# Two transformer layers: causal flow attention, softmax attention, FP4 gated feed-forward

A Trainium2 kernel in Tile, and a series of changes to it. Each change is traced through the code, then its result is given.

The kernel runs each sequence in groups of 512 rows through three Python generators: `linear_attention`, then `dense` one period later (two `ffn` passes whose weights stream through `w_ff`), then `attention_and_fp4` once a sequence's groups are done. In each period `merged` interleaves the pieces of the running generators by (done + 0.5)/share, and then drains whatever is left. Matmuls go to six one-bank `mm` tiles and transposes to two `tr` tiles; the vector and scalar engines evacuate, and with GpSimd they normalise and quantise into the shared tags `t256` (9 slots) and `t512` (13 slots). Dependencies between instructions follow the order in which the code emits them. A tile waits for a slot of its tag, and tiles of a tag are first written in code order.

## The inputs

The reference program's inputs, by name, type and shape:

~~~text
L0_attn_inputs: float32 [8, 1024, 256]
L0_attn_attn_mask: bool [256, 256]
L0_attn_Wq: float32 [256, 256]
L0_attn_bq: float32 [256]
L0_attn_Wk: float32 [256, 256]
L0_attn_bk: float32 [256]
L0_attn_Wv: float32 [256, 256]
L0_attn_bv: float32 [256]
L0_attn_Wo: float32 [256, 256]
L0_attn_bo: float32 [256]
L0_attn_ln1_g: float32 [256]
L0_attn_ln1_b: float32 [256]
L0_attn_W1: float32 [256, 1024]
L0_attn_b1: float32 [1024]
L0_attn_W2: float32 [1024, 256]
L0_attn_b2: float32 [256]
L0_attn_ln2_g: float32 [256]
L0_attn_ln2_b: float32 [256]
L0_ffn_w1: float32 [256, 1024]
L0_ffn_b1: float32 [1024]
L0_ffn_w2: float32 [1024, 256]
L0_ffn_b2: float32 [256]
L1_attn_W_qkv: float32 [768, 256]
L1_attn_b_qkv: float32 [768]
L1_ffn_w_gate: float32 [704, 256]
L1_ffn_w_up: float32 [704, 256]
L1_ffn_w_down: float32 [256, 704]
~~~

## The kernel

This version passes the check below.

~~~python
from contextlib import ExitStack
import concourse.bass as bass
import concourse.tile as tile
from concourse import mybir
from concourse._compat import with_exitstack
from concourse.masks import make_block_diagonal, make_identity, make_upper_triangular
F32 = mybir.dt.float32
I32 = mybir.dt.int32
BF16 = mybir.dt.bfloat16
AF = mybir.ActivationFunctionType
ALU = mybir.AluOpType
AX = mybir.AxisListType
P = 128
D = 256
H = 16
DH = D // H
FF = 1024
NF = FF // P
INTER = 704
V_PADS = 6
W_FF = 5
QB = 16
G = 4
GT = G * P
LN_EPS = 1e-5
ATT_EPS = 1e-6
INTER_TILES = [(t * P, min(P, INTER - t * P)) for t in range((INTER + P - 1) // P)]
@with_exitstack
def block_stack_kernel(ctx: ExitStack, tc: tile.TileContext, a: dict, out: bass.AP):
    nc = tc.nc
    x_dram = a["L0_attn_inputs"]
    B, L, _ = x_dram.shape
    NCH = L // P
    NG = NCH // G
    const = ctx.enter_context(tc.tile_pool(name="const", bufs=1))
    big = ctx.enter_context(tc.tile_pool(name="big", bufs=1))
    wk = ctx.enter_context(tc.tile_pool(name="wk", bufs=2))
    sm = ctx.enter_context(tc.tile_pool(name="sm", bufs=4))
    hbm = ctx.enter_context(tc.tile_pool(name="hbm", bufs=1, space=bass.MemoryType.DRAM))
    ps = ctx.enter_context(tc.tile_pool(name="ps", bufs=6, space=bass.MemoryType.PSUM))
    pt = ctx.enter_context(tc.tile_pool(name="pt", bufs=2, space=bass.MemoryType.PSUM))
    def mm_bank():
        bank = ps.tile([P, 512], F32, tag="mm", name="mm")
        return bank
    def t256(name):
        t = wk.tile([P, D], F32, tag="t256", name=name, bufs=9)
        return t
    def t512(name):
        t = wk.tile([P, 512], F32, tag="t512", name=name, bufs=13)
        return t
    def t704(name):
        t = wk.tile([P, INTER], F32, tag="t704", name=name, bufs=3)
        return t
    def kept(shape, name, bufs):
        t = big.tile(shape, F32, tag=name, name=name, bufs=bufs)
        return t
    def small(shape, name, bufs=4):
        t = sm.tile(shape, F32, tag=name, name=name, bufs=bufs)
        return t
    def load_row(name, width):
        t = const.tile([P, width], F32, tag=f"b_{name}", name=f"b_{name}")
        nc.sync.dma_start(out=t, in_=a[name].partition_broadcast(P))
        return t
    def load_tiles(name, width, kt):
        t = const.tile([P, kt, width], F32, tag=f"w_{name}", name=f"w_{name}")
        nc.sync.dma_start(out=t, in_=a[name].rearrange("(k p) n -> p k n", p=P))
        return t
    def load_cols(name, n):
        t = const.tile([P, n], F32, tag=f"c_{name}", name=f"c_{name}")
        nc.sync.dma_start(out=t, in_=a[name])
        return t
    ident = const.tile([P, P], F32, name="ident")
    make_identity(nc, ident)
    triu = const.tile([P, P], F32, name="triu")
    make_upper_triangular(nc, triu)
    bdiag = const.tile([P, P], F32, name="bdiag")
    make_block_diagonal(nc, bdiag, DH)
    parity = const.tile([P, 2], F32, name="parity")
    nc.vector.tensor_reduce(
        parity, bdiag.rearrange("p (g e d) -> p e g d", e=2, d=DH), AX.XY, ALU.max
    )
    neghalf = const.tile([P, 1], F32, name="neghalf")
    nc.vector.memset(neghalf, -0.5)
    one = const.tile([P, 1], F32, name="one")
    nc.vector.memset(one, 1.0)
    hsum = const.tile([P, 4, 32], F32, name="hsum")
    nc.vector.memset(hsum, 0.0)
    for b in range(4):
        nc.vector.tensor_copy(
            hsum[:, b, 8 * b : 8 * b + 8], bdiag.rearrange("p (h d) -> p h d", d=DH)[:, :, 0]
        )
    pos_i = const.tile([P, P], I32, name="pos_i")
    for t in range(G):
        nc.gpsimd.iota(
            pos_i[32 * t : 32 * t + 32, :], pattern=[[1, P]], base=t * P + 1, channel_multiplier=0
        )
    pos = const.tile([P, P], F32, name="pos")
    nc.vector.tensor_copy(pos, pos_i)
    rpos = const.tile([P, NG, P], F32, name="rpos")
    for g in range(NG):
        nc.vector.tensor_scalar(rpos[:, g, :], pos, float(g * GT), None, ALU.add)
    nc.vector.reciprocal(rpos, rpos)
    row_i = const.tile([P, 1], I32, name="row_i")
    nc.gpsimd.iota(row_i, pattern=[[0, 1]], base=0, channel_multiplier=1)
    nc.vector.tensor_scalar(row_i, row_i, 16, None, ALU.bitwise_and)
    src = const.tile([P, 1], F32, name="src")
    nc.vector.tensor_copy(src, row_i)
    nc.vector.tensor_scalar(src, src, 1.0 / 16.0, None, ALU.mult)
    sink = const.tile([P, 1], F32, name="sink")
    nc.vector.tensor_scalar(sink, src, -1.0, 1.0, ALU.mult, ALU.add)
    sign = const.tile([P, 1], F32, name="sign")
    nc.vector.tensor_scalar(sign, src, 2.0, -1.0, ALU.mult, ALU.add)
    upper = const.tile([P, 1], F32, name="upper")
    nc.vector.tensor_scalar(upper, sink, 3e38, 1.0, ALU.mult, ALU.add)
    lower = const.tile([P, 1], F32, name="lower")
    nc.vector.tensor_scalar(lower, upper, -1.0, None, ALU.mult)
    same = const.tile([P, G, 32], F32, name="same")
    nc.vector.tensor_reduce(
        same[:, 0, :], ident.rearrange("p (t r) -> p r t", r=32), AX.X, ALU.add
    )
    front = const.tile([P, G, 32], F32, name="front")
    nc.vector.memset(front, 0.0)
    for t in range(1, G):
        nc.vector.tensor_copy(same[:, t, :], same[:, 0, :])
        nc.vector.tensor_copy(front[: 32 * t, t, :], same[: 32 * t, 0, :])
    v_pads = []
    for i in range(V_PADS):
        v = const.tile([P, H, 32], F32, name=f"v_pad{i}")
        nc.gpsimd.memset(v, 0.0)
        v_pads.append(v)
    def load_x(s, g):
        xg = kept([P, G, D], "xg", 2)
        nc.sync.dma_start(
            out=xg,
            in_=x_dram[s, g * GT : (g + 1) * GT, :].rearrange("(c p) d -> p c d", p=P),
        )
        return xg
    x_next = load_x(0, 0)
    wqkv = const.tile([P, 2, 3 * D], F32, name="wqkv")
    bqk1 = const.tile([P, 4], F32, name="bqk1")
    for i, n in enumerate("qkv"):
        nc.sync.dma_start(
            out=wqkv[:, :, i * D : (i + 1) * D],
            in_=a[f"L0_attn_W{n}"].rearrange("(k p) n -> p k n", p=P),
        )
        if n != "v":
            nc.sync.dma_start(
                out=bqk1[:, 2 * i : 2 * i + 2],
                in_=a[f"L0_attn_b{n}"].rearrange("(k p) -> p k", p=P),
            )
    bv1 = load_row("L0_attn_bv", D)
    wo = load_tiles("L0_attn_Wo", D, 2)
    bo = load_row("L0_attn_bo", D)
    ln1g, ln1b = load_row("L0_attn_ln1_g", D), load_row("L0_attn_ln1_b", D)
    b1 = load_cols("L0_attn_b1", NF)
    b2 = load_row("L0_attn_b2", D)
    ln2g, ln2b = load_row("L0_attn_ln2_g", D), load_row("L0_attn_ln2_b", D)
    fb1 = load_cols("L0_ffn_b1", NF)
    fb2 = load_row("L0_ffn_b2", D)
    wv3 = const.tile([P, 2, D], F32, name="wv3")
    nc.sync.dma_start(
        out=wv3, in_=a["L1_attn_W_qkv"][:, 2 * D :].rearrange("(k p) n -> p k n", p=P)
    )
    bsm = load_cols("L1_attn_b_qk", 4)
    bsv = load_row("L1_attn_b_v", D)
    wqk = const.tile([P, 2, D], F32, name="wqk")
    bqk = const.tile([P, 2], F32, name="bqk")
    wgT = const.tile([P, 2, INTER], F32, name="wgT")
    wuT = const.tile([P, 2, INTER], F32, name="wuT")
    wdT = const.tile([P, len(INTER_TILES), D], F32, name="wdT")
    def ln_stats(src):
        st = small([P, 6], "ln_st")
        nc.vector.bn_stats(st, src)
        mv = small([P, 2], "ln_mv")
        nc.vector.bn_aggr(mv, st)
        ve = small([P, 1], "ln_ve")
        nc.gpsimd.tensor_scalar(ve, mv[:, 1:2], LN_EPS, 1.0, ALU.add, ALU.mult)
        rstd = small([P, 1], "ln_rstd")
        nc.gpsimd.tensor_tensor(rstd, ve, neghalf, ALU.pow)
        return mv[:, 0:1], rstd
    def layernorm(dst, src):
        mean, rstd = ln_stats(src)
        nc.vector.tensor_scalar(dst, src, mean, rstd, ALU.subtract, ALU.mult)
    def layernorm_affine(dst, src, gain, shift):
        mean, rstd = ln_stats(src)
        nc.vector.scalar_tensor_tensor(src, src, mean, gain, ALU.subtract, ALU.mult)
        nc.vector.scalar_tensor_tensor(dst, src, rstd, shift, ALU.mult, ALU.add)
    def transposed(dst, srcs, copy):
        bank = pt.tile([P, 4, P], F32, tag="tr", name="tr")
        for i, src in enumerate(srcs):
            nc.tensor.transpose(bank[:, i, :], src, ident)
        copy(dst, bank[:, : len(srcs), :])
    def halves(t):
        return [t[:, 0:P], t[:, P : 2 * P]]
    def two(t):
        return t.rearrange("p (k t) -> p k t", k=2)
    def ffn(inT, wa, ba, func, wb, finish):
        acc = None
        before = None
        for f in range(NF + 1):
            hidden = None
            if f < NF:
                w = big.tile([P, 2 * D], F32, tag="w_ff", name="w_ff", bufs=W_FF)
                cols = slice(f * P, (f + 1) * P)
                nc.sync.dma_start(
                    out=two(w[:, :D]), in_=a[wa][:, cols].rearrange("(k p) n -> p k n", p=P)
                )
                nc.sync.dma_start(out=w[:, D:], in_=a[wb][cols, :])
                bank = mm_bank()
                for k in range(2):
                    nc.tensor.matmul(
                        bank,
                        lhsT=w[:, k * P : (k + 1) * P],
                        rhs=inT[:, k, :],
                        start=k == 0,
                        stop=k == 1,
                    )
                hidden = t512("hidden"), w
                nc.scalar.activation(hidden[0], bank, func, bias=ba[:, f : f + 1])
            if before is not None:
                h, w = before
                acc = acc or [mm_bank(), mm_bank()]
                for c in range(G):
                    half = c % 2
                    nc.tensor.matmul(
                        acc[c // 2][:, half * D : (half + 1) * D],
                        lhsT=h[:, c * P : (c + 1) * P],
                        rhs=w[:, D:],
                        start=f == 1 and half == 0,
                        stop=f == NF,
                        skip_group_check=True,
                    )
            before = hidden
            yield
        for c in range(G):
            half = c % 2
            finish(c, acc[c // 2][:, half * D : (half + 1) * D])
            yield
    def blocks(t, width):
        return t[:, :width].rearrange("p (b e) -> p b e", e=QB)
    def wide(v, rows, nb):
        return v.unsqueeze(2).to_broadcast([rows, nb, QB])
    def fp4_exact(src, dst, rows, width, temp):
        nb = width // QB
        src, dst = src[:rows, :width], dst[:rows, :width]
        amax = small([P, D // QB], "q_amax", 2)[:rows, :nb]
        nc.vector.tensor_reduce(
            amax, blocks(src, width), AX.X, ALU.max, apply_absolute_value=True
        )
        s = small([P, D // QB], "q_s", 2)[:rows, :nb]
        r = small([P, D // QB], "q_r", 2)[:rows, :nb]
        nc.vector.tensor_scalar(s, amax, 1.0 / 6.0, None, ALU.mult)
        nc.vector.scalar_tensor_tensor(r, s, -4.0, amax, ALU.mult, ALU.add)
        nc.vector.scalar_tensor_tensor(r, s, -2.0, r, ALU.mult, ALU.add)
        nc.vector.scalar_tensor_tensor(s, r, 1.0 / 6.0, s, ALU.mult, ALU.add)
        nc.vector.tensor_scalar(s, s, 1e-12, None, ALU.max)
        mag = temp("q_mag")[:rows, :width]
        nc.scalar.activation(mag, src, AF.Abs)
        nc.scalar.activation(src, src, AF.Sign)
        lo = temp("q_lo")[:rows, :width]
        hi = temp("q_hi")[:rows, :width]
        over = temp("q_over")[:rows, :width]
        def above(dst_, mid):
            nc.vector.scalar_tensor_tensor(
                blocks(dst_, width), wide(s, rows, nb), mid, blocks(mag, width), ALU.mult, ALU.is_lt
            )
        def add_above(acc, mid):
            above(over, mid)
            nc.vector.tensor_tensor(acc, acc, over, ALU.add)
        above(hi, 5.0)
        nc.vector.tensor_scalar(hi, hi, 2.0, None, ALU.mult)
        above(lo, 0.25)
        for mid in (3.5, 2.5):
            add_above(hi, mid)
        for mid in (0.75, 1.25, 1.75):
            add_above(lo, mid)
        nc.vector.scalar_tensor_tensor(lo, hi, 2.0, lo, ALU.mult, ALU.add)
        nc.vector.tensor_scalar(s, s, 0.5, None, ALU.mult)
        nc.vector.tensor_tensor(blocks(lo, width), blocks(lo, width), wide(s, rows, nb), ALU.mult)
        nc.gpsimd.tensor_tensor(dst, lo, src, ALU.mult)
    def fp4(src, width):
        nb = width // QB
        src = src[:, :width]
        amax = small([P, INTER // QB], "x_amax", 2)[:, :nb]
        nc.vector.tensor_reduce(
            amax, blocks(src, width), AX.X, ALU.max, apply_absolute_value=True
        )
        sc = small([P, INTER // QB], "x_s", 2)[:, :nb]
        nc.vector.tensor_scalar(sc, amax, 1.0 / 6.0, 1e-12, ALU.mult, ALU.max)
        rc = small([P, INTER // QB], "x_r", 2)[:, :nb]
        nc.vector.reciprocal(rc, sc)
        nc.vector.scalar_tensor_tensor(
            blocks(src, width), blocks(src, width), 1.0 - 2.0**-23, wide(rc, P, nb), ALU.mult, ALU.mult
        )
        c = wk.tile([P, INTER], BF16, tag="q_c", name="q_c", bufs=2)[:, :width]
        nc.scalar.activation(c, src, AF.Square, scale=(2.0**22 / 6.0) ** 0.5)
        nc.vector.tensor_scalar(c, c, 2.0**22 * 4.0 / 3.0, None, ALU.add)
        nc.vector.tensor_tensor(src, src, c, ALU.add)
        nc.vector.tensor_tensor(src, src, c, ALU.subtract)
        nc.vector.tensor_tensor(blocks(src, width), blocks(src, width), wide(sc, P, nb), ALU.mult)
    def fp4_weights():
        pieces = []
        for name, dstT in (("L1_ffn_w_gate", wgT), ("L1_ffn_w_up", wuT)):
            for r0, rows in INTER_TILES:
                raw = t256("w_raw")
                nc.sync.dma_start(out=raw[:rows, :], in_=a[name][r0 : r0 + rows, :])
                quant = t256("w_quant")
                fp4_exact(raw, quant, rows, D, t256)
                pieces.append(
                    [
                        (dstT[:, k, r0 : r0 + rows], quant[:rows, k * P : (k + 1) * P])
                        for k in range(2)
                    ]
                )
                yield from turn_weights(pieces, 1)
        for n in range(2):
            for c0 in range(0, INTER, D):
                width = min(D, INTER - c0)
                raw = t256("w_raw")
                nc.sync.dma_start(
                    out=raw[:, :width],
                    in_=a["L1_ffn_w_down"][n * P : (n + 1) * P, c0 : c0 + width],
                )
                quant = t256("w_quant")
                fp4_exact(raw, quant, P, width, t256)
                piece = []
                for f0 in range(0, width, P):
                    rows = min(P, width - f0)
                    dst = wdT[:rows, (c0 + f0) // P, n * P : (n + 1) * P]
                    piece.append((dst, quant[:, f0 : f0 + rows]))
                pieces.append(piece)
                yield from turn_weights(pieces, 1)
        yield from turn_weights(pieces, 0)
    def turn_weights(pieces, left):
        while len(pieces) > left:
            bank = pt.tile([P, 4, P], F32, tag="tr", name="tr")
            for k, (dst, src) in enumerate(pieces.pop(0)):
                rows, cols = src.shape
                nc.tensor.transpose(bank[:cols, k, :rows], src, ident[:rows, :rows])
                nc.scalar.copy(dst, bank[:cols, k, :rows])
        yield
    def softmax_weights():
        turned = []
        for i in range(2):
            raw = two(t512("wqk_raw"))
            nc.sync.dma_start(
                out=raw,
                in_=a["L1_attn_W_qkv"][:, i * D : (i + 1) * D].rearrange("(k p) n -> p k n", p=P),
            )
            t = two(t512("wqk_T"))
            for f in range(2):
                transposed(
                    t[:, f, :].rearrange("p (k t) -> p k t", k=2),
                    [raw[:, k, f * P : (f + 1) * P] for k in range(2)],
                    nc.scalar.copy,
                )
            turned.append(t)
        for e in range(2):
            bank = mm_bank()
            for f in range(2):
                nc.tensor.matmul(
                    bank[:, :D],
                    lhsT=turned[0][:, f, e * P : (e + 1) * P],
                    rhs=turned[1][:, f, :],
                    start=f == 0,
                    stop=f == 1,
                )
            nc.scalar.mul(wqk[:, e, :], bank[:, :D], 1.0 / 16.0)
            bank = mm_bank()
            for f in range(2):
                nc.tensor.matmul(
                    bank[:, 0:1],
                    lhsT=turned[1][:, f, e * P : (e + 1) * P],
                    rhs=bsm[:, f : f + 1],
                    start=f == 0,
                    stop=f == 1,
                )
            nc.scalar.mul(bqk[:, e : e + 1], bank[:, 0:1], 1.0 / 16.0)
    def v_columns(v, pairs):
        return bass.AP(
            tensor=v.tensor,
            offset=v.offset + 64 * pairs.start,
            ap=[list(v.ap[0]), [64, len(pairs)], [64 - DH, 2], [1, DH]],
        )
    def staggered(stages, n):
        for step in range(n + len(stages) - 1):
            for k in range(len(stages) - 1, -1, -1):
                if 0 <= step - k < n:
                    stages[k](step - k)
                    yield
    weight_pieces = fp4_weights()
    def head_sums(prods):
        bank = mm_bank()[:, :P]
        for b, prod in enumerate(prods):
            for t in range(G):
                nc.tensor.matmul(
                    bank[32 * t : 32 * t + 32, :],
                    lhsT=hsum[:, b, :],
                    rhs=prod[:, t * P : (t + 1) * P],
                    start=b == 0,
                    stop=b == 3,
                    skip_group_check=True,
                )
        return bank
    def spread(packed, tiles):
        flat = hbm.tile([32, GT], F32, tag="packed", name="packed", bufs=4)
        nc.sync.dma_start(out=flat.rearrange("r (t l) -> t r l", l=P), in_=packed)
        out = {}
        for b in tiles:
            t = out[b] = t512("spread")
            nc.sync.dma_start(
                out=t,
                in_=bass.AP(
                    tensor=flat.tensor,
                    offset=flat.offset + 8 * b * GT,
                    ap=[[GT, 8], [0, DH], [1, GT]],
                ),
            )
        return out
    def running(out, cur, carry, b, first, last):
        nc.vector.tensor_tensor_scan(
            out,
            one.to_broadcast([P, GT]),
            cur,
            ATT_EPS if first else carry[:, b : b + 1],
            ALU.mult,
            ALU.add,
        )
        if not last:
            nc.vector.tensor_copy(carry[:, b : b + 1], out[:, GT - 1 :])
    next_pad = 0
    def linear_attention(s, g, past, res, hT):
        nonlocal x_next, next_pad
        xg = x_next
        if (s, g) != (B - 1, NG - 1):
            x_next = load_x(s + (g + 1) // NG, (g + 1) % NG)
        first, last = g == 0, g == NG - 1
        if first:
            past["cur"] = small([P, 4], "carry_cur", 2)
            past["w"] = small([P, 4], "carry_w", 2)
        n0T = two(kept([P, 2 * GT], "inT", 3))
        vs = []
        for i in range(G):
            n0 = t256("n0")
            layernorm(n0, xg[:, i, :])
            here = slice(i * P, (i + 1) * P)
            transposed(n0T[:, :, here], halves(n0), nc.scalar.copy)
            rc = kept([P, D], "res", 16)
            nc.gpsimd.tensor_tensor(rc, n0, bo, ALU.add)
            res.append(rc)
            bank = mm_bank()
            for k in range(2):
                nc.tensor.matmul(
                    bank[:, :D],
                    lhsT=n0T[:, k, here],
                    rhs=wqkv[:, k, 2 * D :],
                    start=k == 0,
                    stop=k == 1,
                )
            v = t256("v")
            nc.vector.tensor_tensor(v, bank[:, :D], bv1, ALU.add)
            vs.append(v)
            yield
        cur = []
        for b in range(4):
            bank = mm_bank()
            for k in range(2):
                nc.tensor.matmul(
                    bank,
                    lhsT=wqkv[:, k, b * P : (b + 1) * P],
                    rhs=n0T[:, k, :],
                    start=k == 0,
                    stop=k == 1,
                )
            t = kept([P, GT], "qk", 6)
            nc.scalar.activation(t, bank, AF.Sigmoid, bias=bqk1[:, b : b + 1])
            cur.append(t)
            yield
        prods = [None] * 4
        for b in (2, 0, 3, 1):
            other = (b + 2) % 4
            prods[other] = t512("prod")
            running(prods[other], cur[b], past["cur"], b, first, last)
            nc.vector.scalar_tensor_tensor(
                prods[other], cur[other], ATT_EPS, prods[other], ALU.add, ALU.mult
            )
            yield
        bank = head_sums(prods)
        r1 = small([P, P], "r1", 2)
        nc.vector.reciprocal(r1, bank)
        flow = small([P, P], "flow", 2)
        nc.vector.scalar_tensor_tensor(flow, pos, float(g * GT), r1, ALU.add, ALU.mult)
        weighted = spread(flow, (2, 0, 3, 1))
        yield
        for b in (2, 0, 3, 1):
            other = (b + 2) % 4
            w = weighted[b]
            nc.vector.tensor_tensor(w, cur[b], w, ALU.mult)
            prods[other] = t512("prod")
            running(prods[other], w, past["w"], b, first, last)
            nc.vector.scalar_tensor_tensor(
                prods[other], cur[other], ATT_EPS, prods[other], ALU.add, ALU.mult
            )
            yield
        bank = head_sums(prods)
        e = small([P, P], "e", 2)
        nc.vector.tensor_tensor(e, bank, rpos[:, g, :], ALU.mult)
        nc.vector.tensor_scalar(e, e, upper, lower, ALU.min, ALU.max)
        total = small([P, 1], "total", 2)
        nc.scalar.activation(e, e, AF.Exp, scale=sign, accum_out=total)
        yield
        bank = mm_bank()[:, 0:1]
        nc.tensor.matmul(
            bank, lhsT=front.rearrange("p t r -> p (t r)"), rhs=total, start=True, stop=first
        )
        if not first:
            nc.tensor.matmul(
                bank,
                lhsT=same.rearrange("p t r -> p (t r)"),
                rhs=past["total"],
                start=False,
                stop=True,
            )
        if not last:
            if not first:
                nc.vector.tensor_tensor(total, total, past["total"], ALU.add)
            past["total"] = total
        ahead = small([P, 1], "ahead", 2)
        nc.scalar.copy(ahead, bank)
        div = small([P, P], "div", 2)
        nc.vector.tensor_tensor_scan(div, src.to_broadcast([P, P]), e, ahead, ALU.mult, ALU.add)
        nc.vector.tensor_scalar(div, div, sink, None, ALU.add)
        nc.vector.reciprocal(div, div)
        nc.vector.scalar_tensor_tensor(e, pos, float(g * GT), e, ALU.add, ALU.mult)
        nc.vector.tensor_scalar(e, e, src, None, ALU.mult)
        nc.vector.scalar_tensor_tensor(e, r1, sink, e, ALU.mult, ALU.add)
        scale = small([P, P], "scale", 2)
        nc.vector.tensor_tensor(scale, e, div, ALU.mult)
        wide_scale = spread(scale, (0, 1))
        bank = pt.tile([P, 4, P], F32, tag="tr", name="tr")
        nc.tensor.transpose(bank[:, 0, :], scale, ident)
        comp = small([P, G, 32], "comp", 2)
        nc.scalar.copy(comp, bank[:, 0, :].rearrange("p (t r) -> p t r", r=32))
        yield
        pads = []
        for i in range(G):
            pad = v_pads[(next_pad + i) % V_PADS]
            nc.vector.tensor_tensor(
                v_columns(pad, range(H // 2)),
                vs[i].rearrange("p (j e d) -> p j e d", e=2, d=DH),
                comp[:, i, H:].rearrange("p (j e) -> p j e", e=2).unsqueeze(3)
                .to_broadcast([P, H // 2, 2, DH]),
                ALU.mult,
            )
            pads.append(pad)
            yield
        next_pad += G
        for b in range(2):
            nc.vector.tensor_tensor(cur[b], cur[b], wide_scale[b], ALU.mult)
        yield
        scored, hs = {}, {}
        def score(i):
            here = slice(i * P, (i + 1) * P)
            qz = t512("qz").rearrange("p (k e t) -> p k e t", k=2, e=2)
            for k in range(2):
                for e in range(2):
                    nc.scalar.activation(
                        qz[:, k, e, :], cur[k][:, here], AF.Copy, scale=parity[:, e : e + 1]
                    )
            scored[i] = []
            for r in range(4):
                rows = slice(32 * r, 32 * r + 32)
                bank = mm_bank()
                for k in range(2):
                    nc.tensor.matmul(
                        bank[:, k * D : (k + 1) * D],
                        lhsT=cur[2 + k][rows, here],
                        rhs=qz[rows, k, :, :],
                        start=True,
                        stop=True,
                    )
                sc = t512("sc").rearrange("p (n t) -> p n t", n=4)
                nc.vector.tensor_tensor(
                    sc,
                    bank.rearrange("p (n t) -> p n t", n=4),
                    triu.unsqueeze(1).to_broadcast([P, 4, P]),
                    ALU.mult,
                )
                scored[i].append(sc)
        def attend(i):
            here = slice(i * P, (i + 1) * P)
            kv, scores, pad = past.get("kv"), scored.pop(i), pads[i]
            bank = mm_bank()[:, :D]
            for k in range(2):
                if kv is not None:
                    nc.tensor.matmul(
                        bank[:, k * P : (k + 1) * P],
                        lhsT=kv[:, k, :],
                        rhs=cur[k][:, here],
                        start=k == 0,
                        stop=False,
                        skip_group_check=True,
                    )
            for k in range(2):
                for e in range(2):
                    for r in range(4):
                        nc.tensor.matmul(
                            bank[32 * r : 32 * r + 32, k * P : (k + 1) * P],
                            lhsT=pad[:, 8 * k + 2 * r + e, :],
                            rhs=scores[r][:, 2 * k + e, :],
                            start=kv is None and k == 0 and e == 0,
                            stop=k == 1 and e == 1,
                            skip_group_check=True,
                        )
            xo = hs[i] = two(t256("xo"))
            nc.scalar.copy(xo, two(bank))
            if last and i == G - 1:
                return
            kT = two(t256("k"))
            transposed(kT, [cur[2 + k][:, here] for k in range(2)], nc.scalar.copy)
            kvbank = mm_bank()
            for k in range(2):
                nc.tensor.matmul(
                    kvbank[:, k * P : (k + 1) * P],
                    lhsT=kT[:, k, :],
                    rhs=v_columns(pad, range(4 * k, 4 * k + 4)),
                    start=True,
                    stop=True,
                )
            new = two(t256("kv"))
            nc.vector.tensor_tensor(
                new,
                two(kvbank[:, :D]),
                bdiag.unsqueeze(1).to_broadcast([P, 2, P]),
                ALU.mult,
            )
            total = past["kv"] = wk.tile([P, 2, P], F32, tag="kv_sum", name="kv_sum", bufs=2)
            if kv is None:
                nc.gpsimd.tensor_copy(total, new)
            else:
                nc.gpsimd.tensor_tensor(total, kv, new, ALU.add)
        def project(i):
            bank = mm_bank()
            for k in range(2):
                nc.tensor.matmul(
                    bank[:, :D], lhsT=hs[i][:, k, :], rhs=wo[:, k, :], start=k == 0, stop=k == 1
                )
            u, rc = t256("u"), res[g * G + i]
            nc.vector.tensor_tensor(u, bank[:, :D], rc, ALU.add)
            hs[i] = t256("h")
            layernorm_affine(hs[i], u, ln1g, ln1b)
            nc.gpsimd.tensor_tensor(rc, hs[i], b2, ALU.add)
        def turn(i):
            transposed(hT[:, :, i * P : (i + 1) * P], halves(hs.pop(i)), nc.scalar.copy)
        yield from staggered([score, attend, project, turn], G)
    def dense(s, g, res, hT, n2T, vt):
        nT = two(kept([P, 2 * GT], "inT", 3))
        def finish(i, y):
            c = g * G + i
            xr = t256("xr")
            nc.sync.dma_start(out=xr, in_=x_dram[s, c * P : (c + 1) * P, :])
            nc.gpsimd.tensor_tensor(xr, xr, ln2b, ALU.add)
            u, xc = t256("u"), res[c]
            nc.vector.tensor_tensor(u, y, xc, ALU.add)
            layernorm_affine(xc, u, ln2g, xr)
            n = t256("n")
            layernorm(n, xc)
            transposed(nT[:, :, i * P : (i + 1) * P], halves(n), nc.scalar.copy)
            nc.gpsimd.tensor_tensor(xc, xc, fb2, ALU.add)
        yield from ffn(hT, "L0_attn_W1", b1, AF.Gelu, "L0_attn_W2", finish)
        n2 = two(kept([P, 2 * GT], "n2T", 4))
        n2T.append(n2)
        vg = kept([P, G, D], "vt", 4)
        vt.append(vg)
        def finish(i, y):
            xc = res[g * G + i]
            nc.vector.tensor_tensor(xc, y, xc, ALU.add)
            n = t256("n")
            layernorm(n, xc)
            here = slice(i * P, (i + 1) * P)
            transposed(n2[:, :, here], halves(n), nc.scalar.copy)
            bank = mm_bank()
            for k in range(2):
                nc.tensor.matmul(
                    bank[:, :D], lhsT=n2[:, k, here], rhs=wv3[:, k, :], start=k == 0, stop=k == 1
                )
            nc.vector.tensor_tensor(vg[:, i, :], bank[:, :D], bsv, ALU.add)
        yield from ffn(nT, "L0_ffn_w1", fb1, AF.Relu, "L0_ffn_w2", finish)
    def attention_and_fp4(s, res, n2T, vt):
        probs, normed, hids = {}, {}, {}
        def attention(c):
            g, i = divmod(c, G)
            qT = two(t256("qT"))
            bank = mm_bank()
            for e in range(2):
                for k in range(2):
                    nc.tensor.matmul(
                        bank[:, e * P : (e + 1) * P],
                        lhsT=wqk[:, k, e * P : (e + 1) * P],
                        rhs=n2T[g][:, k, i * P : (i + 1) * P],
                        start=k == 0,
                        stop=k == 1,
                    )
            for e in range(2):
                nc.scalar.activation(
                    qT[:, e, :], bank[:, e * P : (e + 1) * P], AF.Identity, bias=bqk[:, e : e + 1]
                )
            mx = small([P, NG], "mx")
            banks = []
            for kb in range(NG):
                bank = mm_bank()
                for e in range(2):
                    nc.tensor.matmul(
                        bank, lhsT=qT[:, e, :], rhs=n2T[kb][:, e, :], start=e == 0, stop=e == 1
                    )
                nc.vector.tensor_reduce(mx[:, kb : kb + 1], bank, AX.X, ALU.max)
                banks.append(bank)
            nmax = small([P, 1], "nmax")
            nc.vector.tensor_reduce(nmax, mx, AX.X, ALU.max, negate=True)
            sums = small([P, NG], "sums")
            probs[c] = [sums]
            for kb in range(NG):
                prob = t512("prob")
                nc.scalar.activation(
                    prob, banks[kb], AF.Exp, bias=nmax, accum_out=sums[:, kb : kb + 1]
                )
                probs[c].append(prob)
        def values(c):
            sums, *prob = probs.pop(c)
            probT = []
            for kb in range(NG):
                tp = t512("probT").rearrange("p (k t) -> p k t", k=G)
                transposed(
                    tp,
                    [prob[kb][:, j * P : (j + 1) * P] for j in range(G)],
                    nc.scalar.copy if kb % 2 else nc.vector.tensor_copy,
                )
                probT.append(tp)
            rsum = small([P, 1], "rsum")
            nc.vector.tensor_reduce(rsum, sums, AX.X, ALU.add)
            nc.vector.reciprocal(rsum, rsum)
            bank = mm_bank()
            for j in range(NCH):
                nc.tensor.matmul(
                    bank[:, :D],
                    lhsT=probT[j // G][:, j % G, :],
                    rhs=vt[j // G][:, j % G, :],
                    start=j == 0,
                    stop=j == NCH - 1,
                )
            nc.vector.scalar_tensor_tensor(res[c], bank[:, :D], rsum, res[c], ALU.mult, ALU.add)
            n = normed[c] = t256("n3")
            layernorm(n, res[c])
            fp4(n, D)
        def gate(c):
            xqT = two(t256("xqT"))
            transposed(xqT, halves(normed.pop(c)), nc.scalar.copy)
            hid = hids[c] = t704("hid")
            for j0 in range(0, INTER, INTER // 2):
                cols = slice(j0, j0 + INTER // 2)
                gb, ub = mm_bank()[:, : INTER // 2], mm_bank()[:, : INTER // 2]
                for bank, wT in ((gb, wgT), (ub, wuT)):
                    for k in range(2):
                        nc.tensor.matmul(
                            bank,
                            lhsT=xqT[:, k, :],
                            rhs=wT[:, k, cols],
                            start=k == 0,
                            stop=k == 1,
                        )
                nc.scalar.activation(hid[:, cols], gb, AF.Silu)
                nc.vector.tensor_tensor(hid[:, cols], hid[:, cols], ub, ALU.mult)
            fp4(hid, INTER)
        def down(c):
            hid = hids.pop(c)
            hqT = [t512("hqT").rearrange("p (k t) -> p k t", k=4) for _ in range(2)]
            transposed(hqT[0], [hid[:, f0 : f0 + P] for f0, _ in INTER_TILES[:4]], nc.scalar.copy)
            bank = pt.tile([P, 4, P], F32, tag="tr", name="tr")
            for k, (f0, rows) in enumerate(INTER_TILES[4:]):
                nc.tensor.transpose(bank[:rows, k, :], hid[:, f0 : f0 + rows], ident)
                nc.scalar.copy(hqT[1][:rows, k, :], bank[:rows, k, :])
            bank = mm_bank()
            for k, (f0, rows) in enumerate(INTER_TILES):
                nc.tensor.matmul(
                    bank[:, :D],
                    lhsT=hqT[k // 4][:rows, k % 4, :],
                    rhs=wdT[:rows, k, :],
                    start=k == 0,
                    stop=k == len(INTER_TILES) - 1,
                )
            y = t256("y")
            nc.vector.tensor_tensor(y, bank[:, :D], res[c], ALU.add)
            nc.sync.dma_start(out=out[s, c * P : (c + 1) * P, :], in_=y)
        yield from staggered([attention, values, gate, down], NCH)
    def merged(parts):
        done = [0] * len(parts)
        total = sum(n for _, n in parts)
        for _ in range(total):
            i = min(
                (i for i in range(len(parts)) if done[i] < parts[i][1]),
                key=lambda i: (done[i] + 0.5) / parts[i][1],
            )
            done[i] += 1
            next(parts[i][0], None)
        for part, _ in parts:
            for _ in part:
                pass
    def some(pieces, n):
        for _ in range(n):
            next(pieces, None)
            yield
    seqs = [{"past": {}, "res": [], "n2T": [], "vt": []} for _ in range(B)]
    flows, inputs = B * NG, {}
    for period in range(flows + 3):
        parts = []
        if period < flows:
            s, g = divmod(period, NG)
            q = seqs[s]
            inputs[period] = two(kept([P, 2 * GT], "inT", 3))
            parts.append((linear_attention(s, g, q["past"], q["res"], inputs[period]), 41))
        if 0 < period <= flows:
            s, g = divmod(period - 1, NG)
            q = seqs[s]
            parts.append((dense(s, g, q["res"], inputs.pop(period - 1), q["n2T"], q["vt"]), 26))
        if period == 0:
            softmax_weights()
        if period < 3:
            parts.append((some(weight_pieces, 7), 7))
        else:
            s, g = divmod(period - 3, NG)
            if g == 0:
                q = seqs[s]
                later = attention_and_fp4(s, q["res"], q["n2T"], q["vt"])
            parts.append((some(later, 2 * NCH), 2 * NCH))
        merged(parts)
        if period == 2:
            for _ in weight_pieces:
                pass
def layout(inputs):
    import numpy as np
    a = {
        k: np.ascontiguousarray(v)
        for k, v in inputs.items()
        if k not in ("L0_attn_attn_mask", "L1_attn_W_qkv", "L1_attn_b_qkv")
    }
    for name in ("L0_attn_b1", "L0_ffn_b1"):
        a[name] = np.ascontiguousarray(a[name].reshape(NF, P).T)
    w, b = np.asarray(inputs["L1_attn_W_qkv"]), np.asarray(inputs["L1_attn_b_qkv"])
    a["L1_attn_W_qkv"] = np.ascontiguousarray(w.T)
    a["L1_attn_b_qk"] = np.ascontiguousarray(b[: 2 * D].reshape(4, P).T)
    a["L1_attn_b_v"] = np.ascontiguousarray(b[2 * D :])
    return a
def program(arrays):
    import concourse.bacc as bacc
    nc = bacc.Bacc("TRN2", target_bir_lowering=False, num_devices=1)
    args = {
        n: nc.dram_tensor(f"in_{n}_dram", v.shape, mybir.dt.from_np(v.dtype), kind="ExternalInput").ap()
        for n, v in arrays.items()
    }
    out = nc.dram_tensor("out_0_dram", arrays["L0_attn_inputs"].shape, F32, kind="ExternalOutput").ap()
    with tile.TileContext(nc) as tc:
        block_stack_kernel(tc, args, out)
    return nc
def kernel(**inputs):
    from concourse.bass_utils import run_bass_kernel_spmd
    arrays = layout(inputs)
    nc = program(arrays)
    r = run_bass_kernel_spmd(nc, [{f"in_{n}_dram": v for n, v in arrays.items()}], core_ids=[0])
    return r.results[0]["out_0_dram"]
~~~

## The check

Each version is built for the chip and then run in the instruction-level simulator with its race detector on. The run must end, and the outputs must be finite and agree with the reference within bounds. A version can fail by a data race (a PSUM bank conflict among them), a semaphore race, a deadlock, NaN or inf, wrong values, a read of memory that it has not written, or a refusal by the build. The simulator fills memory that was never written with NaN and refuses most reads of bytes that still belong to an earlier tile. Tile gives a tile its slot at its first write; tiles of one tag take their slots in the order in which the code first writes them, while other ready work may be reordered; a deadlock over slots is found when the kernel is built.

## Change 1, to the kernel above

~~~diff
--- before.py
+++ after.py
@@ -194,7 +194,7 @@
         return [t[:, 0:P], t[:, P : 2 * P]]
     def two(t):
         return t.rearrange("p (k t) -> p k t", k=2)
-    def ffn(inT, wa, ba, func, wb, finish):
+    def ffn(inT, wa, ba, func, wb, done):
         acc = None
         before = None
         for f in range(NF + 1):
@@ -206,7 +206,7 @@
                     out=two(w[:, :D]), in_=a[wa][:, cols].rearrange("(k p) n -> p k n", p=P)
                 )
                 nc.sync.dma_start(out=w[:, D:], in_=a[wb][cols, :])
-                bank = mm_bank()
+                bank = mm_bank()[:, : 2 * P]
                 for k in range(2):
                     nc.tensor.matmul(
                         bank,
@@ -215,26 +215,23 @@
                         start=k == 0,
                         stop=k == 1,
                     )
-                hidden = t512("hidden"), w
+                hidden = t256("hidden"), w
                 nc.scalar.activation(hidden[0], bank, func, bias=ba[:, f : f + 1])
             if before is not None:
                 h, w = before
-                acc = acc or [mm_bank(), mm_bank()]
-                for c in range(G):
-                    half = c % 2
+                if acc is None:
+                    acc = mm_bank()
+                    done.append(acc)
+                for c in range(2):
                     nc.tensor.matmul(
-                        acc[c // 2][:, half * D : (half + 1) * D],
+                        acc[:, c * D : (c + 1) * D],
                         lhsT=h[:, c * P : (c + 1) * P],
                         rhs=w[:, D:],
-                        start=f == 1 and half == 0,
+                        start=f == 1 and c == 0,
                         stop=f == NF,
                         skip_group_check=True,
                     )
             before = hidden
-            yield
-        for c in range(G):
-            half = c % 2
-            finish(c, acc[c // 2][:, half * D : (half + 1) * D])
             yield
     def blocks(t, width):
         return t[:, :width].rearrange("p (b e) -> p b e", e=QB)
@@ -653,39 +650,71 @@
         def turn(i):
             transposed(hT[:, :, i * P : (i + 1) * P], halves(hs.pop(i)), nc.scalar.copy)
         yield from staggered([score, attend, project, turn], G)
+    def beside(pieces, others):
+        for _ in pieces:
+            yield
+            if next(others, others) is not others:
+                yield
+        for _ in others:
+            yield
+    norms_left = iter(())
     def dense(s, g, res, hT, n2T, vt):
+        nonlocal norms_left
         nT = two(kept([P, 2 * GT], "inT", 3))
-        def finish(i, y):
-            c = g * G + i
-            xr = t256("xr")
-            nc.sync.dma_start(out=xr, in_=x_dram[s, c * P : (c + 1) * P, :])
-            nc.gpsimd.tensor_tensor(xr, xr, ln2b, ALU.add)
-            u, xc = t256("u"), res[c]
-            nc.vector.tensor_tensor(u, y, xc, ALU.add)
-            layernorm_affine(xc, u, ln2g, xr)
-            n = t256("n")
-            layernorm(n, xc)
-            transposed(nT[:, :, i * P : (i + 1) * P], halves(n), nc.scalar.copy)
-            nc.gpsimd.tensor_tensor(xc, xc, fb2, ALU.add)
-        yield from ffn(hT, "L0_attn_W1", b1, AF.Gelu, "L0_attn_W2", finish)
         n2 = two(kept([P, 2 * GT], "n2T", 4))
         n2T.append(n2)
         vg = kept([P, G, D], "vt", 4)
         vt.append(vg)
-        def finish(i, y):
-            xc = res[g * G + i]
-            nc.vector.tensor_tensor(xc, y, xc, ALU.add)
-            n = t256("n")
-            layernorm(n, xc)
-            here = slice(i * P, (i + 1) * P)
-            transposed(n2[:, :, here], halves(n), nc.scalar.copy)
-            bank = mm_bank()
-            for k in range(2):
-                nc.tensor.matmul(
-                    bank[:, :D], lhsT=n2[:, k, here], rhs=wv3[:, k, :], start=k == 0, stop=k == 1
-                )
-            nc.vector.tensor_tensor(vg[:, i, :], bank[:, :D], bsv, ALU.add)
-        yield from ffn(nT, "L0_ffn_w1", fb1, AF.Relu, "L0_ffn_w2", finish)
+        def norms_1(half, acc):
+            ns = {}
+            def add(j):
+                c = g * G + 2 * half + j
+                xr = t256("xr")
+                nc.sync.dma_start(out=xr, in_=x_dram[s, c * P : (c + 1) * P, :])
+                nc.gpsimd.tensor_tensor(xr, xr, ln2b, ALU.add)
+                u, xc = t256("u"), res[c]
+                nc.vector.tensor_tensor(u, acc[0][:, j * D : (j + 1) * D], xc, ALU.add)
+                layernorm_affine(xc, u, ln2g, xr)
+            def norm(j):
+                xc = res[g * G + 2 * half + j]
+                n = ns[j] = t256("n")
+                layernorm(n, xc)
+                nc.gpsimd.tensor_tensor(xc, xc, fb2, ALU.add)
+            def turn(j):
+                i = 2 * half + j
+                transposed(nT[:, :, i * P : (i + 1) * P], halves(ns[j]), nc.scalar.copy)
+            return staggered([add, norm, turn], 2)
+        def norms_2(half, acc):
+            ns = {}
+            def norm(j):
+                xc = res[g * G + 2 * half + j]
+                nc.vector.tensor_tensor(xc, acc[0][:, j * D : (j + 1) * D], xc, ALU.add)
+                n = ns[j] = t256("n")
+                layernorm(n, xc)
+            def turn(j):
+                i = 2 * half + j
+                here = slice(i * P, (i + 1) * P)
+                transposed(n2[:, :, here], halves(ns[j]), nc.scalar.copy)
+                bank = mm_bank()
+                for k in range(2):
+                    nc.tensor.matmul(
+                        bank[:, :D],
+                        lhsT=n2[:, k, here],
+                        rhs=wv3[:, k, :],
+                        start=k == 0,
+                        stop=k == 1,
+                    )
+                nc.vector.tensor_tensor(vg[:, i, :], bank[:, :D], bsv, ALU.add)
+            return staggered([norm, turn], 2)
+        for norms, src, ws in (
+            (norms_1, hT, ("L0_attn_W1", b1, AF.Gelu, "L0_attn_W2")),
+            (norms_2, nT, ("L0_ffn_w1", fb1, AF.Relu, "L0_ffn_w2")),
+        ):
+            for half in range(2):
+                acc = []
+                here = slice(2 * half * P, (2 * half + 2) * P)
+                yield from beside(ffn(src[:, :, here], *ws, acc), norms_left)
+                norms_left = norms(half, acc)
     def attention_and_fp4(s, res, n2T, vt):
         probs, normed, hids = {}, {}, {}
         def attention(c):
@@ -821,7 +850,9 @@
         if 0 < period <= flows:
             s, g = divmod(period - 1, NG)
             q = seqs[s]
-            parts.append((dense(s, g, q["res"], inputs.pop(period - 1), q["n2T"], q["vt"]), 26))
+            parts.append((dense(s, g, q["res"], inputs.pop(period - 1), q["n2T"], q["vt"]), 56))
+        elif period == flows + 1:
+            parts.append((norms_left, 4))
         if period == 0:
             softmax_weights()
         if period < 3:
~~~

The change runs each `ffn` over half of the columns with `hidden` in `t256`, and defers each half's normalisation, through `norms_left`, into the following `ffn`, across calls of `dense`. Two things are to be checked: whether every `acc` bank held by `norms_left` is freed without needing a later `mm` tile, and whether `norms_2` writes all of `n2` and `vg` before `attention` and `values` read them.

When an `ffn` ends, `norms_left` holds one `acc`, an `mm` bank. Its readers are `add(0)` and `add(1)` in `norms_1`, and `norm(0)` and `norm(1)` in `norms_2`. In `norms_2`, `turn(0)` takes an `mm` tile before `norm(1)` is emitted, but `norm(1)` adds `acc` into the existing `xc` and reads nothing from `turn(0)`, and `norms_1` takes no `mm` tile. By data alone the bank is freed without a later `mm` tile; in `norms_1`, though, `u` takes its `t256` slot after the next `ffn`'s `hidden`, which needs one.

NG is 2: `later` has 4·NCH pieces and spends `2 * NCH` per period. `dense(s, 1)` runs in period 2s+2 and returns with `norms_2(1, acc)` not started; `attention` starts in period 2s+3. There `dense` has keys 0.5/56, 1.5/56, 2.5/56, and `later` 0.5/16, so only `ffn` at f = 0 and `norm(0)` come first. In period `flows + 1`, `norms_left` comes at 0.5/4, later still.

`attention(0)` then reads `n2T[1][:, e, :]`, 512 columns. The writers of columns 256 to 511, `turn(0)` and `turn(1)`, are not yet emitted, so nothing makes the read wait. It reads unwritten memory, before `values(0)` meets the unfinished `vg`.

Verdict: it reads memory that it has not written, or goes out of bounds.

Result: the version read memory that it had not written, or went out of bounds.

~~~text
RuntimeError: Attempt to read data for sbuf tensor n2T_2337 (id: 538) accessed memory that's partially uninitialized
~~~

## Change 2, to the kernel above

~~~diff
--- before.py
+++ after.py
@@ -194,7 +194,7 @@
         return [t[:, 0:P], t[:, P : 2 * P]]
     def two(t):
         return t.rearrange("p (k t) -> p k t", k=2)
-    def ffn(inT, wa, ba, func, wb, finish):
+    def ffn(inT, wa, ba, func, wb, done):
         acc = None
         before = None
         for f in range(NF + 1):
@@ -206,7 +206,7 @@
                     out=two(w[:, :D]), in_=a[wa][:, cols].rearrange("(k p) n -> p k n", p=P)
                 )
                 nc.sync.dma_start(out=w[:, D:], in_=a[wb][cols, :])
-                bank = mm_bank()
+                bank = mm_bank()[:, : 2 * P]
                 for k in range(2):
                     nc.tensor.matmul(
                         bank,
@@ -215,26 +215,23 @@
                         start=k == 0,
                         stop=k == 1,
                     )
-                hidden = t512("hidden"), w
+                hidden = t256("hidden"), w
                 nc.scalar.activation(hidden[0], bank, func, bias=ba[:, f : f + 1])
             if before is not None:
                 h, w = before
-                acc = acc or [mm_bank(), mm_bank()]
-                for c in range(G):
-                    half = c % 2
+                if acc is None:
+                    acc = mm_bank()
+                    done.append(acc)
+                for c in range(2):
                     nc.tensor.matmul(
-                        acc[c // 2][:, half * D : (half + 1) * D],
+                        acc[:, c * D : (c + 1) * D],
                         lhsT=h[:, c * P : (c + 1) * P],
                         rhs=w[:, D:],
-                        start=f == 1 and half == 0,
+                        start=f == 1 and c == 0,
                         stop=f == NF,
                         skip_group_check=True,
                     )
             before = hidden
-            yield
-        for c in range(G):
-            half = c % 2
-            finish(c, acc[c // 2][:, half * D : (half + 1) * D])
             yield
     def blocks(t, width):
         return t[:, :width].rearrange("p (b e) -> p b e", e=QB)
@@ -653,39 +650,73 @@
         def turn(i):
             transposed(hT[:, :, i * P : (i + 1) * P], halves(hs.pop(i)), nc.scalar.copy)
         yield from staggered([score, attend, project, turn], G)
+    def beside(pieces, others):
+        for _ in pieces:
+            yield
+            if next(others, others) is not others:
+                yield
+        for _ in others:
+            yield
+    norms_left = iter(())
     def dense(s, g, res, hT, n2T, vt):
+        nonlocal norms_left
         nT = two(kept([P, 2 * GT], "inT", 3))
-        def finish(i, y):
-            c = g * G + i
-            xr = t256("xr")
-            nc.sync.dma_start(out=xr, in_=x_dram[s, c * P : (c + 1) * P, :])
-            nc.gpsimd.tensor_tensor(xr, xr, ln2b, ALU.add)
-            u, xc = t256("u"), res[c]
-            nc.vector.tensor_tensor(u, y, xc, ALU.add)
-            layernorm_affine(xc, u, ln2g, xr)
-            n = t256("n")
-            layernorm(n, xc)
-            transposed(nT[:, :, i * P : (i + 1) * P], halves(n), nc.scalar.copy)
-            nc.gpsimd.tensor_tensor(xc, xc, fb2, ALU.add)
-        yield from ffn(hT, "L0_attn_W1", b1, AF.Gelu, "L0_attn_W2", finish)
         n2 = two(kept([P, 2 * GT], "n2T", 4))
         n2T.append(n2)
         vg = kept([P, G, D], "vt", 4)
         vt.append(vg)
-        def finish(i, y):
-            xc = res[g * G + i]
-            nc.vector.tensor_tensor(xc, y, xc, ALU.add)
-            n = t256("n")
-            layernorm(n, xc)
-            here = slice(i * P, (i + 1) * P)
-            transposed(n2[:, :, here], halves(n), nc.scalar.copy)
-            bank = mm_bank()
-            for k in range(2):
-                nc.tensor.matmul(
-                    bank[:, :D], lhsT=n2[:, k, here], rhs=wv3[:, k, :], start=k == 0, stop=k == 1
-                )
-            nc.vector.tensor_tensor(vg[:, i, :], bank[:, :D], bsv, ALU.add)
-        yield from ffn(nT, "L0_ffn_w1", fb1, AF.Relu, "L0_ffn_w2", finish)
+        def norms_1(half, acc):
+            ns = {}
+            def add(j):
+                c = g * G + 2 * half + j
+                xr = t256("xr")
+                nc.sync.dma_start(out=xr, in_=x_dram[s, c * P : (c + 1) * P, :])
+                nc.gpsimd.tensor_tensor(xr, xr, ln2b, ALU.add)
+                u, xc = t256("u"), res[c]
+                nc.vector.tensor_tensor(u, acc[0][:, j * D : (j + 1) * D], xc, ALU.add)
+                layernorm_affine(xc, u, ln2g, xr)
+            def norm(j):
+                xc = res[g * G + 2 * half + j]
+                n = ns[j] = t256("n")
+                layernorm(n, xc)
+                nc.gpsimd.tensor_tensor(xc, xc, fb2, ALU.add)
+            def turn(j):
+                i = 2 * half + j
+                transposed(nT[:, :, i * P : (i + 1) * P], halves(ns[j]), nc.scalar.copy)
+            return staggered([add, norm, turn], 2)
+        def norms_2(half, acc):
+            ns = {}
+            def norm(j):
+                xc = res[g * G + 2 * half + j]
+                nc.vector.tensor_tensor(xc, acc[0][:, j * D : (j + 1) * D], xc, ALU.add)
+                n = ns[j] = t256("n")
+                layernorm(n, xc)
+            def turn(j):
+                i = 2 * half + j
+                here = slice(i * P, (i + 1) * P)
+                transposed(n2[:, :, here], halves(ns[j]), nc.scalar.copy)
+                bank = mm_bank()
+                for k in range(2):
+                    nc.tensor.matmul(
+                        bank[:, :D],
+                        lhsT=n2[:, k, here],
+                        rhs=wv3[:, k, :],
+                        start=k == 0,
+                        stop=k == 1,
+                    )
+                nc.vector.tensor_tensor(vg[:, i, :], bank[:, :D], bsv, ALU.add)
+            return staggered([norm, turn], 2)
+        for norms, src, ws in (
+            (norms_1, hT, ("L0_attn_W1", b1, AF.Gelu, "L0_attn_W2")),
+            (norms_2, nT, ("L0_ffn_w1", fb1, AF.Relu, "L0_ffn_w2")),
+        ):
+            for half in range(2):
+                acc = []
+                here = slice(2 * half * P, (2 * half + 2) * P)
+                yield from beside(ffn(src[:, :, here], *ws, acc), norms_left)
+                norms_left = norms(half, acc)
+        if g == NG - 1:
+            yield from norms_left
     def attention_and_fp4(s, res, n2T, vt):
         probs, normed, hids = {}, {}, {}
         def attention(c):
~~~

The change splits each `ffn` into two column halves, defers each half's normalisation into the next `ffn`, and lets `dense` finish `norms_left` at a sequence's last group, its share in `merged` staying 26. Two things are to be checked: whether the last group's `n2` and `vg` are fully written before `attention_and_fp4` reads them, and whether the nine `t256` slots, now including `hidden`, always free in first-write order.

NG is 2, since `later` has 4·NCH pieces and spends `2 * NCH` per period. `dense(s, 1)` runs in period 2s+2, ends with `yield from norms_left`, and `merged` drains every part. `attention_and_fp4` starts in period 2s+3, so `n2` and `vg` are complete.

With two sequences or more, period 2 runs `linear_attention(1, 0)`, `dense(0, 1)` and the weights with shares 41, 26 and 7. The order is linear 0, dense 0, linear 1, dense 1, linear 2, weights 0, linear 3, dense 2, with dense 3 later. Before weights 0, `t256` holds three `v`, `hidden` (f = 0) and the `n` of `norm(0)`: five, besides an older `w_quant` that leaves by transposes in weights 0 which need no new `t256` tile. `w_raw`, `q_mag`, `q_hi` and `q_lo` make nine. `q_over` needs a tenth, and those four wait for it.

The `v` tiles wait for the pads, which need linear 3. `hidden` waits for `acc` in dense 2, whose `mm` tile follows linear 3's. `n` waits for `turn(0)` in dense 3, whose `tr` tile follows linear 3's. Both of linear 3's tiles need its `n0`, a `t256` tile behind `q_over`. The circle is closed.

Verdict: it deadlocks.

Result: the version deadlocked.

~~~text
DeadlockException: Deadlock detected!
Tile xg_3604 (needed by I-3605, InstDMACopy from kernel.py::133) is waiting for a slot of tag 'xg' (without tag= or offset=, a tile's tag is its name) of pool 'big' (bufs=2); all of that tag's slots are held by xg_1048, xg_2336.
Tile w_ff_2712 (needed by I-2713, InstDMACopy from kernel.py::205) is waiting for a slot of tag 'w_ff' (without tag= or offset=, a tile's tag is its name) of pool 'big' (bufs=5); all of that tag's slots are held by w_ff_2365, w_ff_2487, w_ff_2521, w_ff_2595, w_ff_2652.
Tile q_over_2443 (needed by I-2447, InstTensorScalarPtr from kernel.py::261) is waiting for a slot of tag 't256' of pool 'wk' (bufs=9); all of that tag's slots are held by hidden_2371, n_2395, q_hi_2442, q_lo_2441, q_mag_2438, v_2360, v_2392, v_2424, w_raw_2426.
[cut]
~~~

## Change 3, to the kernel above

~~~diff
--- before.py
+++ after.py
@@ -821,7 +821,7 @@
         if 0 < period <= flows:
             s, g = divmod(period - 1, NG)
             q = seqs[s]
-            parts.append((dense(s, g, q["res"], inputs.pop(period - 1), q["n2T"], q["vt"]), 26))
+            parts.append((dense(s, g, q["res"], inputs.pop(period - 1), q["n2T"], q["vt"]), 56))
         if period == 0:
             softmax_weights()
         if period < 3:
~~~

The change raises the step count that `merged` is given for `dense` from 26 to 56, which alters how its pieces interleave with those of the other generators. Two things are to be checked: whether `merged` still emits every piece of `dense` once when the count differs from its number of yields, and whether the slots of `t256`, `t512`, `inT` and `mm` can always be freed in the new first-write order.

`merged` calls `next(parts[i][0], None)` as often as the shares add up to. Each `ffn` yields NF + 1 = 9 times and then 4 times around `finish`, so `dense` has 26 pieces; the other 30 calls meet an exhausted generator and do nothing. Each piece is emitted once, in its own order. `linear_attention` fills `hT` for the next period's `dense`, and `attention_and_fp4` reads `n2T` and `vt` in later periods than those in which `dense` writes them.

Pieces are emitted one at a time, so what counts is what each part keeps. In `t256`, `dense` has two tiles at once inside `finish` and none between pieces; with four `v`, one `n0` and one `normed` tile that is eight of 9. Once the pads have used the `v`, linear attention holds at most four others (`h`, `xo`, `k` and `kv`). A weight piece adds five to four `v`, nine, and the older `w_quant` leaves by transposes that need none of them.

In `t512`, two `hidden` join at most five tiles of linear attention and four of softmax attention: 11 of 13. In `inT`, `dense` holds `hT`, then `nT`, and linear attention `n0T`, then its output: two of 3. In `mm`, two `acc` stand beside at most two banks: four of 6.

Verdict: it passes the check.

Result: the version passed the check.
